# A change to a kernel

A Trainium2 kernel in Tile for eight cores. Each change is traced through the code before it is run; then its result is given, and at the end why.

## The inputs

From the reference program:

~~~python
kernel_name = 'mk_prb_d1_jaxref_r4_b65854'
~~~

The reference program's inputs, by name, type and shape, before any split over the cores:

~~~text
L0_attn_x: bfloat16 [2, 2048, 512]
L0_attn_in_proj_w: bfloat16 [2048, 512]
L0_attn_conv_w: bfloat16 [1024, 4]
L0_attn_conv_b: bfloat16 [1024]
L0_attn_x_proj_w: bfloat16 [1296, 1024]
L0_attn_dt_proj_w: bfloat16 [16, 16]
L0_attn_dt_proj_b: bfloat16 [16]
L0_attn_A_log: bfloat16 [16]
L0_attn_D: bfloat16 [16]
L0_attn_out_proj_w: bfloat16 [512, 1024]
L0_ffn_w1: bfloat16 [1408, 512]
L0_ffn_w2: bfloat16 [1408, 512]
L0_ffn_w3: bfloat16 [512, 1408]
~~~

## The kernel

This version passes the check below. Lines that stand in the diff are not repeated here, as marked.

~~~python
import numpy as np
import ml_dtypes
from concourse import mybir
import concourse.bass as bass
BF = mybir.dt.bfloat16
F32 = mybir.dt.float32
AF = mybir.ActivationFunctionType
OP = mybir.AluOpType
PS = bass.MemoryType.PSUM
AX = mybir.AxisListType
# ... lines 11 to 16 stand in the diff
        "L0_attn_out_proj_w": eight,
    }
def _consts():
    bf = ml_dtypes.bfloat16
# ... lines 21 to 28 stand in the diff
    lsel = np.zeros((8, 512), np.float32)
    for e in range(2):
        for c in range(4):
            lsel[e * 4 + c, c * 128:(c + 1) * 128] = 1.0
    pc = np.zeros((8, 8), np.float32)
    for rank in range(8):
        q = rank % 4
        pc[rank, 0] = 1.0 if q > 0 else 0.0
        for j in range(3):
# ... lines 38 to 129 stand in the diff
                V.bn_stats(out=st[:, t, :], in_=xt[:, t, :])
# ... lines 131 to 138 stand in the diff
                V.tensor_scalar(xn[:, t, :], xt[:, t, :], mv[:, t, 0:1], rstd[:, t:t + 1], OP.subtract, OP.mult)
            xT = P.tile([128, 4, 512], BF, name="xT")
            xTh = P.tile([128, 4, 4], BF, name="xTh")
            for hf in range(2):
                pt = SM.tile([128, 4, 256], BF, name="pt", tag="s")
                for t in range(2):
# ... lines 145 to 151 stand in the diff
            V.tensor_copy(xTh[:], pt[:])
            gs = P.tile([128, 4], F32, name="gs")
            V.memset(gs[:], 0.0)
            junk = P.tile([88, 1408], BF, name="junk", tag="t_xd2")
            for i in range(2):
                A.activation(junk[:, 0:1024].rearrange("p (a b) -> p a b", a=2), nat12[:, 2 * i:2 * i + 2, :], AF.Abs,
                             accum_out=gs[0:88, i:i + 1])
            A.activation(junk[0:64, :], nat3[:], AF.Abs, accum_out=gs[0:64, 2:3])
            bcast(e_gam[:], gs[:])
            mwx = P.tile([128, 8, 128], BF, name="mwx", tag="t_f1")
            mwbc = P.tile([128, 32, 8], BF, name="mwbc")
            pt = SM.tile([128, 8, 32], BF, name="pt", tag="s")
            for kt in range(8):
                T.transpose(pt[:, kt, :], natbc[:, kt * 128:(kt + 1) * 128], ident[0:32, 0:32])
            A.copy(mwbc[:].rearrange("p i k -> p k i"), pt[:])
            bcast(e_wbc[:], mwbc[:].rearrange("p a b -> p (a b)"))
            pt = SM.tile([128, 8, 128], BF, name="pt", tag="s")
            for kt in range(8):
# ... lines 170 to 296 stand in the diff
            T.matmul(pcs[:, 1, :], lhsT=ones[:], rhs=af, start=True, stop=True)
            pct = SM.tile([16, 512], F32, name="pct", tag="s")
            for c in range(4):
# ... lines 300 to 323 stand in the diff
                for g in range(2):
                    gs_ = slice(g * 512, (g + 1) * 512)
                    pm = MM.tile([128, 512], F32, name="pm", tag="m")
                    for kt in range(8):
                        T.matmul(pm[:], lhsT=xbr[:, kt, t * 128:(t + 1) * 128], rhs=wxv[:, 4 * g:4 * g + 4, kt, :],
# ... lines 329 to 377 stand in the diff
                    for kt in range(4):
                        T.matmul(p_[:], lhsT=w12v[:, :, kt, w_, j], rhs=xT[:, kt, :], start=kt == 0, stop=kt == 3)
# ... lines 380 to 401 stand in the diff
            ew = P.tile([128, 3, 16], F32, name="ew")
            V.tensor_scalar(ew[:, 0, :], Tj[1], pcb[:, 4:5], pcb[:, 1:2], OP.mult, OP.add)
            V.scalar_tensor_tensor(ew[:, 0, :], Tj[2], pcb[:, 5:6], ew[:, 0, :], OP.mult, OP.add)
            V.tensor_scalar(ew[:, 1, :], Tj[2], pcb[:, 5:6], pcb[:, 2:3], OP.mult, OP.add)
# ... lines 406 to 446 stand in the diff
~~~

## The check

Each version is built for the chip and then run in the instruction-level simulator with its race detector on. The run must end, and the outputs must be finite and agree with the reference within bounds. A version can fail by a data race, a semaphore race, a deadlock, NaN or inf, wrong values, a read of memory that it has not written, or a refusal by the build. The simulator fills memory that was never written with NaN and refuses most reads of bytes that still belong to an earlier tile. Tile gives a tile its slot at its first write; tiles of one tag take their slots in the order in which the code first writes them, while other ready work may be reordered; a deadlock over slots is found when the kernel is built.

## Change 1, to the kernel above

~~~diff
--- before.py
+++ after.py
@@ -11,6 +11,7 @@
 def input_shard_spec():
     eight = (("core_a", "core_b", "hbm"), None)
     return {
+        "L0_attn_in_proj_w": eight,
         "L0_ffn_w1": eight,
         "L0_ffn_w2": eight,
         "L0_ffn_w3": eight,
@@ -21,8 +22,6 @@
     k = np.arange(128)
     tri = (k[:, None] <= k[None, :]).astype(np.float32)
     cbf = np.concatenate([np.eye(128, dtype=np.float32), tri], axis=1).astype(bf)
-    m = np.arange(1024)
-    hpind = (np.arange(16)[:, None] == (m // 64)[None, :]).astype(bf)
     col = np.arange(2048) // 128
     r = np.arange(64)
     ind = np.where(((r % 32)[:, None] == col[None, :]) & (r % 32 < 16)[:, None], -1.0, 0.0).astype(bf)
@@ -38,92 +37,98 @@
             pc[rank, 1 + j] = 0.0 if j < q else -30000.0
         pc[rank, 4] = 1.0 if q > 1 else 0.0
         pc[rank, 5] = 1.0 if q > 2 else 0.0
-    return tri, cbf, hpind, ind, lsel.astype(bf), pc
+    return tri, cbf, ind, lsel.astype(bf), pc
 def kernel(tc, ins, outs):
     nc = tc.nc
     out = outs[0].rearrange("b s d -> (b s) d")
     x = ins["L0_attn_x"].rearrange("b s d -> (b s) d")
     win, wxp = ins["L0_attn_in_proj_w"], ins["L0_attn_x_proj_w"]
-    tri_d, cbf_d, hpind_d, ind_d, lsel_d, pc_d = (nc.inline_tensor(a, name=n) for a, n in zip(
-        _consts(), ("k_tri", "k_cbf", "k_hpind", "k_ind", "k_lsel", "k_pc")))
+    tri_d, cbf_d, ind_d, lsel_d, pc_d = (nc.inline_tensor(a, name=n) for a, n in zip(
+        _consts(), ("k_tri", "k_cbf", "k_ind", "k_lsel", "k_pc")))
     stg = nc.dram_tensor("stg", [8, 128, 1056], BF)
     cst_d = nc.dram_tensor("cst_d", [2, 16, 512], BF)
     V, A, G, T, S = nc.vector, nc.scalar, nc.gpsimd, nc.tensor, nc.sync
+    def heads(ap, n=8):
+        return ap.rearrange("p (h q) -> p h q", h=n)
+    def over(ap, n=8):
+        return ap.unsqueeze(2).to_broadcast([128, n, 64])
     with (
         tc.tile_pool(name="P", bufs=1) as P,
         tc.tile_pool(name="W", bufs=2) as W,
         tc.tile_pool(name="mm", bufs=5, space=PS) as MM,
         tc.tile_pool(name="sm", bufs=3, space=PS) as SM,
     ):
-        e_winx = P.tile([128, 8, 512], BF, name="e_winx", tag="t_winx")
-        e_winz = P.tile([128, 8, 512], BF, name="e_winz", tag="t_winz")
+        e_win = [P.tile([128, 8, 512], BF, name=f"e_win{i}", tag=f"t_win{i}") for i in range(2)]
         e_wx = P.tile([128, 8, 1024], BF, name="e_wx", tag="t_wx")
         e_wbc = P.tile([128, 8, 256], BF, name="e_wbc", tag="t_m3")
         e_w12 = P.tile([128, 8, 1408], BF, name="e_w12")
         e_w3o = P.tile([128, 8, 1216], BF, name="e_w3o")
         e_gam = P.tile([128, 8, 4], F32, name="e_gam")
         outg = nc.dram_tensor("outg", [4, 8, 128, 512], BF)
-        shared = [e_winx[:], e_winz[:], e_wx[:], e_wbc[:], e_w12[:], e_w3o[:], e_gam[:], stg[:], outg[:]]
-        with tc.collective(replica_groups=[list(range(8))], shared_outs=shared, sems=12) as cc:
+        shared = [e_win[0][:], e_win[1][:], e_wx[:], e_wbc[:], e_w12[:], e_w3o[:], e_gam[:], stg[:], outg[:]]
+        with (
+            tc.collective(replica_groups=[list(range(8))], shared_outs=shared, sems=12) as cc,
+            tc.manual_schedule(engines={mybir.EngineType.PE}),
+        ):
             sems = list(cc.sems)
             def bcast(dst, src, acq=None, pat="R p f -> S p R f"):
                 s = sems.pop(0)
                 inc = cc.remote_dma_broadcast_einops(dst, src, remote_sem=s, repeat=pat)
                 cc.wait_inc(s, inc, acquire=[dst if acq is None else acq])
+            A.preload_act_table_set("natural_log_exp_and_others")
             pid = S.partition_id()
-            xt = P.tile([128, 5, 512], BF, name="xt")
-            V.memset(xt[:, 4, :], 0.0)
             natw = P.tile([128, 2, 512], BF, name="natw")
             cbf = P.tile([128, 256], BF, name="cbf")
             ident, trib = cbf[:, 0:128], cbf[:, 128:256]
             A.dma_start(out=cbf[:], in_=cbf_d[:, :])
-            S.dma_start(out=natw[:, 0, :], in_=win[bass.ds(pid * 128, 128), :])
-            S.dma_start(out=xt[:, 0:4, :], in_=x[bass.ds(pid * 512, 512), :].rearrange("(t p) d -> p t d", p=128))
+            A.dma_start(out=natw[:], in_=win.rearrange("(i p) d -> p i d", p=128))
+            nat12 = P.tile([88, 4, 512], BF, name="nat12", tag="t_m0")
+            nat3 = P.tile([64, 1408], BF, name="nat3", tag="t_xd1")
+            nato = P.tile([64, 1024], BF, name="nato")
+            xt = P.tile([128, 5, 512], BF, name="xt")
+            V.memset(xt[:, 4, :], 0.0)
+            xr = x[bass.ds(pid * 512, 512), :].rearrange("(t p) d -> p t d", p=128)
+            S.dma_start(out=xt[:, 0:2, :], in_=xr[:, 0:2])
+            S.dma_start(out=xt[:, 2:4, :], in_=xr[:, 2:4])
             S.dma_start(out=xt[0:3, 4, :], in_=x[bass.ds((pid * 512 + 4093) % 4096, 3), :])
             pcb = P.tile([128, 8], F32, name="pcb")
             S.dma_start(out=pcb[:], in_=pc_d[bass.ds(pid, 1), :].to_broadcast([128, 8]))
-            S.dma_start(out=natw[:, 1, :], in_=win[bass.ds(pid * 128 + 1024, 128), :])
-            nat12 = P.tile([88, 4, 512], BF, name="nat12", tag="t_m0")
-            nat3 = P.tile([64, 1408], BF, name="nat3", tag="t_xd1")
-            nato = P.tile([64, 1024], BF, name="nato")
             A.dma_start(out=nat12[:, 0:2, :], in_=ins["L0_ffn_w1"].rearrange("(b p) d -> p b d", p=88))
             A.dma_start(out=nat12[:, 2:4, :], in_=ins["L0_ffn_w2"].rearrange("(b p) d -> p b d", p=88))
             A.dma_start(out=nat3[:], in_=ins["L0_ffn_w3"][:, :])
             natx = P.tile([128, 1024], BF, name="natx", tag="t_f0")
             natbc = P.tile([32, 1024], BF, name="natbc", tag="t_f2")
+            S.dma_start(out=natbc[:], in_=wxp[bass.ds(pid * 32 + 1040, 32), :])
             S.dma_start(out=natx[:], in_=wxp[bass.ds(pid * 128, 128), :])
-            S.dma_start(out=natbc[:], in_=wxp[bass.ds(pid * 32 + 1040, 32), :])
             wdt = P.tile([16, 1024], BF, name="wdt")
-            S.dma_start(out=wdt[:], in_=wxp[1024:1040, :])
             dtwT = P.tile([16, 16], BF, name="dtwT")
             cwb = P.tile([128, 8, 4], BF, name="cwb")
             cbb = P.tile([128, 8], BF, name="cbb")
             rows = P.tile([128, 48], BF, name="rows")
             with nc.allow_non_contiguous_dma(reason="small weights"):
-                S.dma_start(out=dtwT[:], in_=ins["L0_attn_dt_proj_w"].rearrange("h r -> r h"))
                 S.dma_start(out=cwb[:], in_=ins["L0_attn_conv_w"].rearrange("(m p) k -> p m k", p=128))
                 S.dma_start(out=cbb[:], in_=ins["L0_attn_conv_b"][:].rearrange("(m p) -> p m", p=128))
+                S.dma_start(out=wdt[:], in_=wxp[1024:1040, :])
+                S.dma_start(out=dtwT[:], in_=ins["L0_attn_dt_proj_w"].rearrange("h r -> r h"))
             for i, nm in enumerate(("L0_attn_dt_proj_b", "L0_attn_A_log", "L0_attn_D")):
-                A.dma_start(out=rows[:, i * 16:(i + 1) * 16], in_=ins[nm][:].partition_broadcast(128))
-            A.dma_start(out=nato[:], in_=ins["L0_attn_out_proj_w"][:, :])
+                S.dma_start(out=rows[:, i * 16:(i + 1) * 16], in_=ins[nm][:].partition_broadcast(128))
+            S.dma_start(out=nato[:], in_=ins["L0_attn_out_proj_w"][:, :])
             tri = P.tile([128, 128], F32, name="tri")
-            A.dma_start(out=tri[:], in_=tri_d[:, :])
+            S.dma_start(out=tri[:], in_=tri_d[:, :])
             ones = P.tile([128, 128], F32, name="ones")
-            G.memset(ones[:], 1.0)
-            hpind = P.tile([16, 1024], BF, name="hpind")
-            A.dma_start(out=hpind[:], in_=hpind_d[:, :])
+            V.memset(ones[:], 1.0)
             rx = P.tile([72, 2048], BF, name="rx")
-            A.dma_start(out=rx[0:64, :], in_=ind_d[:, :])
+            S.dma_start(out=rx[0:64, :], in_=ind_d[:, :])
             lx = P.tile([72, 512], BF, name="lx")
             V.memset(lx[:], 0.0)
-            A.dma_start(out=lx[64:72, :], in_=lsel_d[:, :])
-            for i, e_w in enumerate((e_winx, e_winz)):
+            S.dma_start(out=lx[64:72, :], in_=lsel_d[:, :])
+            for i in range(2):
                 pt = SM.tile([128, 512], BF, name="pt", tag="s")
                 for kt in range(4):
                     T.transpose(pt[:, kt * 128:(kt + 1) * 128], natw[:, i, kt * 128:(kt + 1) * 128], ident)
                 mw = P.tile([128, 512], BF, name=f"mw{i}")
-                A.copy(mw[:], pt[:])
-                bcast(e_w[:], mw[:])
+                V.tensor_copy(mw[:], pt[:])
+                bcast(e_win[i][:], mw[:])
             st = P.tile([128, 5, 6], F32, name="st")
             mv = P.tile([128, 5, 2], F32, name="mv")
             for t in range(5):
@@ -131,8 +136,8 @@
                 V.bn_aggr(out=mv[:, t, :], in_=st[:, t, :])
             rstd = P.tile([128, 5], F32, name="rstd")
             V.tensor_scalar(rstd[:], mv[:, :, 1], 1e-5, None, OP.add)
-            A.activation(rstd[:], rstd[:], AF.Sqrt)
-            V.reciprocal(rstd[:], rstd[:])
+            A.activation(rstd[:], rstd[:], AF.Ln)
+            A.activation(rstd[:], rstd[:], AF.Exp, scale=-0.5)
             V.tensor_scalar(rstd[:, 4:5], rstd[:, 4:5], pcb[:, 0:1], None, OP.mult)
             xn = P.tile([128, 5, 512], BF, name="xn", tag="t_m2")
             for t in range(5):
@@ -145,7 +150,7 @@
                     for kt in range(4):
                         T.transpose(pt[:, kt, t * 128:(t + 1) * 128],
                                     xn[:, hf * 2 + t, kt * 128:(kt + 1) * 128], ident)
-                V.tensor_copy(xT[:, :, hf * 256:(hf + 1) * 256], pt[:])
+                (A.copy if hf else V.tensor_copy)(xT[:, :, hf * 256:(hf + 1) * 256], pt[:])
             pt = SM.tile([128, 4, 4], BF, name="pt", tag="s")
             for kt in range(4):
                 T.transpose(pt[:, kt, :], xn[0:4, 4, kt * 128:(kt + 1) * 128], ident[0:4, 0:4])
@@ -170,127 +175,115 @@
                 T.transpose(pt[:, kt, :], natx[:, kt * 128:(kt + 1) * 128], ident)
             A.copy(mwx[:], pt[:])
             bcast(e_wx[:], mwx[:].rearrange("p a b -> p (a b)"))
-            dtW = P.tile([128, 8, 16], BF, name="dtW")
-            pw = SM.tile([128, 8, 16], F32, name="pw", tag="s")
-            for kt in range(8):
-                T.matmul(pw[:, kt, :], lhsT=wdt[:, kt * 128:(kt + 1) * 128], rhs=dtwT[:], start=True, stop=True)
-            V.tensor_copy(dtW[:], pw[:])
             cw = P.tile([128, 8, 4], F32, name="cw")
             cb = P.tile([128, 8], F32, name="cb")
             rowf = P.tile([128, 48], F32, name="rowf")
             V.tensor_copy(cw[:], cwb[:])
             V.tensor_copy(cb[:], cbb[:])
             V.tensor_copy(rowf[:], rows[:])
-            Drow = P.tile([128, 1024], BF, name="Drow")
-            G.tensor_copy(Drow[:].rearrange("p (h q) -> p h q", h=16),
-                          rowf[:, 32:48].unsqueeze(2).to_broadcast([128, 16, 64]))
-            ph = SM.tile([128, 8, 4], F32, name="ph", tag="s")
-            for m in range(8):
-                for kt in range(4):
-                    T.matmul(ph[:, m, :], lhsT=e_winx[:, m, kt * 128:(kt + 1) * 128], rhs=xTh[:, kt, :],
-                             start=kt == 0, stop=kt == 3)
-            xh = P.tile([128, 8, 4], BF, name="xh")
-            A.copy(xh[:], ph[:])
+            def wi(z, m, kt):
+                return e_win[m % 2][:, z * 4 + m // 2, kt * 128:(kt + 1) * 128]
+            xb = P.tile([128, 8, 520], BF, name="xb", tag="t_m1")
             xbr = P.tile([128, 8, 512], BF, name="xbr", tag="t_xbr")
-            for m in range(8):
-                pm = MM.tile([128, 512], F32, name="pm", tag="m")
-                for kt in range(4):
-                    T.matmul(pm[:], lhsT=e_winx[:, m, kt * 128:(kt + 1) * 128], rhs=xT[:, kt, :],
-                             start=kt == 0, stop=kt == 3)
-                xb = W.tile([128, 520], BF, name="xb", tag="b1k", bufs=4)
-                A.copy(xb[:, 4:516], pm[:])
-                V.tensor_copy(xb[:, 1:4], xh[:, m, 0:3])
-                acc = W.tile([128, 512], F32, name="acc", tag="f2k", bufs=3)
-                V.tensor_scalar(acc[:], xb[:, 1:513], cw[:, m, 0:1], None, OP.mult)
-                for k in range(1, 4):
-                    V.scalar_tensor_tensor(acc[:], xb[:, 1 + k:513 + k], cw[:, m, k:k + 1], acc[:], OP.mult, OP.add)
-                A.activation(xbr[:, m, :], acc[:], AF.Silu, bias=cb[:, m:m + 1])
             sz = P.tile([128, 8, 512], BF, name="sz")
-            for m in range(8):
-                pm = MM.tile([128, 512], F32, name="pm", tag="m")
-                for kt in range(4):
-                    T.matmul(pm[:], lhsT=e_winz[:, m, kt * 128:(kt + 1) * 128], rhs=xT[:, kt, :],
-                             start=kt == 0, stop=kt == 3)
-                A.activation(sz[:, m, :], pm[:], AF.Silu)
+            dtW = P.tile([128, 8, 16], BF, name="dtW")
+            for par in range(2):
+                ph = SM.tile([128, 4, 4], F32, name="ph", tag="s")
+                for i in range(4):
+                    for kt in range(4):
+                        T.matmul(ph[:, i, :], lhsT=wi(0, 2 * i + par, kt), rhs=xTh[:, kt, :], start=kt == 0, stop=kt == 3)
+                V.tensor_copy(xb[:, par:8:2, 1:4], ph[:, :, 0:3])
+                for i in range(4):
+                    m = 2 * i + par
+                    pm = MM.tile([128, 512], F32, name="pm", tag="m")
+                    for kt in range(4):
+                        T.matmul(pm[:], lhsT=wi(0, m, kt), rhs=xT[:, kt, :], start=kt == 0, stop=kt == 3)
+                    A.copy(xb[:, m, 4:516], pm[:])
+                    acc = W.tile([128, 512], F32, name="acc", tag="f2k", bufs=3)
+                    A.activation(acc[:], pm[:], AF.Identity, scale=cw[:, m, 3:4], bias=cb[:, m:m + 1])
+                    for k in range(3):
+                        V.scalar_tensor_tensor(acc[:], xb[:, m, 1 + k:513 + k], cw[:, m, k:k + 1], acc[:], OP.mult, OP.add)
+                    A.activation(xbr[:, m, :], acc[:], AF.Silu)
+                    pm = MM.tile([128, 512], F32, name="pm", tag="m")
+                    for kt in range(4):
+                        T.matmul(pm[:], lhsT=wi(1, m, kt), rhs=xT[:, kt, :], start=kt == 0, stop=kt == 3)
+                    A.activation(sz[:, m, :], pm[:], AF.Silu)
+            pw = SM.tile([128, 8, 16], F32, name="pw", tag="s")
+            for kt in range(8):
+                T.matmul(pw[:, kt, :], lhsT=wdt[:, kt * 128:(kt + 1) * 128], rhs=dtwT[:], start=True, stop=True)
+            V.tensor_copy(dtW[:], pw[:])
             gsum = P.tile([128, 4], F32, name="gsum")
+            thr = P.tile([128, 4], F32, name="thr")
+            nthr = P.tile([128, 4], F32, name="nthr")
             V.tensor_reduce(gsum[:], e_gam[:].rearrange("p r k -> p k r"), AX.X, OP.add)
             pg = SM.tile([128, 4], F32, name="pg", tag="s")
             T.matmul(pg[:], lhsT=ones[:], rhs=gsum[:], start=True, stop=True)
-            thr = P.tile([128, 4], F32, name="thr")
-            nthr = P.tile([128, 4], F32, name="nthr")
             V.tensor_scalar(thr[:], pg[:], 1.0 / 720896.0, 1e-8, OP.mult, OP.add)
             V.tensor_scalar(nthr[:], thr[:], -0.5, None, OP.mult)
             V.tensor_scalar(thr[:], thr[:], 0.5, None, OP.mult)
-            q12 = P.tile([88, 4, 512], BF, name="q12", tag="t_m1")
+            q12 = P.tile([88, 4, 512], BF, name="q12", tag="t_win1")
             q3 = P.tile([64, 1408], BF, name="q3", tag="t_xd0")
-            for i in range(2):
-                w_ = nat12[:, 2 * i:2 * i + 2, :]
-                q_ = q12[:, 2 * i:2 * i + 2, :]
-                V.tensor_scalar(q_, w_, thr[0:88, i:i + 1], None, OP.is_gt)
-                V.scalar_tensor_tensor(q_, w_, nthr[0:88, i:i + 1], q_, OP.is_lt, OP.subtract)
-            V.tensor_scalar(q3[:], nat3[:], thr[0:64, 2:3], None, OP.is_gt)
-            V.scalar_tensor_tensor(q3[:], nat3[:], nthr[0:64, 2:3], q3[:], OP.is_lt, OP.subtract)
-            mw12 = P.tile([128, 16, 4, 2, 11], BF, name="mw12", tag="t_xd2")
-            for hf in range(2):
-                pt = SM.tile([128, 2, 352], BF, name="pt", tag="s")
-                for k in range(2):
-                    kt = hf * 2 + k
-                    for a in range(4):
-                        T.transpose(pt[:, k, a * 88:(a + 1) * 88], q12[:, a, kt * 128:(kt + 1) * 128], ident[0:88, 0:88])
-                    V.tensor_scalar(mw12[:, :, kt].rearrange("p i w j -> p w i j"),
-                                    pt[:, k, :].rearrange("p (w i j) -> p w i j", w=2, i=16), -1.0, None, OP.mult)
-            bcast(e_w12[:], mw12[:].rearrange("p a b c d -> p (a b c d)"))
-            mw3o = P.tile([128, 19, 64], BF, name="mw3o", tag="t_xd3")
-            q3v = q3[:].rearrange("p (h j) -> p j h", j=11)
-            pt = SM.tile([128, 11, 64], BF, name="pt", tag="s")
-            for j in range(11):
-                T.transpose(pt[:, j, :], q3v[:, j], ident[0:64, 0:64])
-            V.tensor_scalar(mw3o[:, 0:11, :], pt[:], -0.5, None, OP.mult)
-            pt = SM.tile([128, 8, 64], BF, name="pt", tag="s")
-            for j in range(8):
-                T.transpose(pt[:, j, :], nato[:, j * 128:(j + 1) * 128], ident[0:64, 0:64])
-            V.tensor_copy(mw3o[:, 11:19, :], pt[:])
-            bcast(e_w3o[:], mw3o[:].rearrange("p a b -> p (a b)"))
+            def quant12():
+                for i in range(2):
+                    w_ = nat12[:, 2 * i:2 * i + 2, :]
+                    q_ = q12[:, 2 * i:2 * i + 2, :]
+                    V.tensor_scalar(q_, w_, thr[0:88, i:i + 1], None, OP.is_gt)
+                    V.scalar_tensor_tensor(q_, w_, nthr[0:88, i:i + 1], q_, OP.is_lt, OP.subtract)
+                mw12 = P.tile([128, 16, 4, 2, 11], BF, name="mw12", tag="t_xd2")
+                for hf in range(2):
+                    pt = SM.tile([128, 2, 352], BF, name="pt", tag="s")
+                    for k in range(2):
+                        kt = hf * 2 + k
+                        for a in range(4):
+                            T.transpose(pt[:, k, a * 88:(a + 1) * 88], q12[:, a, kt * 128:(kt + 1) * 128],
+                                        ident[0:88, 0:88])
+                        V.tensor_scalar(mw12[:, :, kt].rearrange("p i w j -> p w i j"),
+                                        pt[:, k, :].rearrange("p (w i j) -> p w i j", w=2, i=16), -1.0, None, OP.mult)
+                bcast(e_w12[:], mw12[:].rearrange("p a b c d -> p (a b c d)"))
+            def quant3():
+                V.tensor_scalar(q3[:], nat3[:], thr[0:64, 2:3], None, OP.is_gt)
+                V.scalar_tensor_tensor(q3[:], nat3[:], nthr[0:64, 2:3], q3[:], OP.is_lt, OP.subtract)
+                mw3o = P.tile([128, 19, 64], BF, name="mw3o", tag="t_xd3")
+                q3v = q3[:].rearrange("p (h j) -> p j h", j=11)
+                pt = SM.tile([128, 11, 64], BF, name="pt", tag="s")
+                for j in range(11):
+                    T.transpose(pt[:, j, :], q3v[:, j], ident[0:64, 0:64])
+                V.tensor_scalar(mw3o[:, 0:11, :], pt[:], -0.5, None, OP.mult)
+                pt = SM.tile([128, 8, 64], BF, name="pt", tag="s")
+                for j in range(8):
+                    T.transpose(pt[:, j, :], nato[:, j * 128:(j + 1) * 128], ident[0:64, 0:64])
+                A.copy(mw3o[:, 11:19, :], pt[:])
+                bcast(e_w3o[:], mw3o[:].rearrange("p a b -> p (a b)"))
+            wxv = e_wx[:].rearrange("p r (k c) -> p r k c", k=8)
+            wbcv = e_wbc[:].rearrange("p r (i k) -> p (r i) k", k=8)
+            kord = (0, 2, 4, 6, 1, 3, 5, 7)
             pd = SM.tile([128, 4, 16], F32, name="pd", tag="s")
             for t in range(4):
-                for kt in range(8):
+                for kt in kord:
                     T.matmul(pd[:, t, :], lhsT=xbr[:, kt, t * 128:(t + 1) * 128], rhs=dtW[:, kt, :],
                              start=kt == 0, stop=kt == 7)
-            wxv = e_wx[:].rearrange("p r (k c) -> p r k c", k=8)
-            wbcv = e_wbc[:].rearrange("p r (i k) -> p (r i) k", k=8)
+            v = P.tile([128, 4, 16], F32, name="v")
+            V.tensor_tensor(v[:], pd[:], rowf[:, 0:16].unsqueeze(1).to_broadcast([128, 4, 16]), OP.add)
+            av = P.tile([128, 4, 16], F32, name="av")
+            nA = P.tile([128, 16], F32, name="nA")
+            A.activation(nA[:], rowf[:, 16:32], AF.Exp)
+            A.activation(av[:], v[:], AF.Abs)
+            A.activation(av[:], av[:], AF.Exp, scale=-1.0)
+            A.activation(av[:], av[:], AF.Ln, bias=1.0)
+            dt = P.tile([128, 4, 16], F32, name="dt")
+            V.scalar_tensor_tensor(dt[:], v[:], 0.0, av[:], OP.max, OP.add)
+            a_ = P.tile([128, 4, 16], F32, name="a_")
+            V.scalar_tensor_tensor(a_[:], dt[:], -1.0, nA[:].unsqueeze(1).to_broadcast([128, 4, 16]), OP.mult, OP.mult)
             bc = []
             for i in range(2):
                 pm = MM.tile([128, 512], F32, name="pm", tag="m")
-                for kt in range(8):
+                for kt in kord:
                     T.matmul(pm[:], lhsT=wbcv[:, i * 128:(i + 1) * 128, kt], rhs=xbr[:, kt, :],
                              start=kt == 0, stop=kt == 7)
                 t_ = P.tile([128, 512], BF, name=f"bc{i}")
                 A.copy(t_[:], pm[:])
                 bc.append(t_)
             BT, CT = bc
-            Btok = P.tile([128, 4, 128], BF, name="Btok")
-            pt = SM.tile([128, 4, 128], BF, name="pt", tag="s")
-            for c in range(4):
-                T.transpose(pt[:, c, :], BT[:, c * 128:(c + 1) * 128], ident)
-            V.tensor_copy(Btok[:], pt[:])
-            Gm = P.tile([128, 4, 128], BF, name="Gm")
-            pgm = SM.tile([128, 4, 128], F32, name="pgm", tag="s")
-            for c in range(4):
-                cs_ = slice(c * 128, (c + 1) * 128)
-                T.matmul(pgm[:, c, :], lhsT=BT[:, cs_], rhs=CT[:, cs_], start=True, stop=True)
-            V.tensor_tensor(Gm[:], pgm[:], trib.unsqueeze(1).to_broadcast([128, 4, 128]), OP.mult)
-            v = P.tile([128, 4, 16], F32, name="v")
-            V.tensor_tensor(v[:], pd[:], rowf[:, 0:16].unsqueeze(1).to_broadcast([128, 4, 16]), OP.add)
-            av = P.tile([128, 4, 16], F32, name="av")
-            A.activation(av[:], v[:], AF.Abs)
-            A.activation(av[:], av[:], AF.Exp, scale=-1.0)
-            A.activation(av[:], av[:], AF.Ln, bias=1.0)
-            dt = P.tile([128, 4, 16], F32, name="dt")
-            V.scalar_tensor_tensor(dt[:], v[:], 0.0, av[:], OP.max, OP.add)
-            nA = P.tile([128, 16], F32, name="nA")
-            A.activation(nA[:], rowf[:, 16:32], AF.Exp)
-            a_ = P.tile([128, 4, 16], F32, name="a_")
-            V.scalar_tensor_tensor(a_[:], dt[:], -1.0, nA[:].unsqueeze(1).to_broadcast([128, 4, 16]), OP.mult, OP.mult)
             pcs = SM.tile([128, 2, 64], F32, name="pcs", tag="s")
             af = a_[:].rearrange("p c h -> p (c h)")
             T.matmul(pcs[:, 0, :], lhsT=tri[:], rhs=af, start=True, stop=True)
@@ -300,24 +293,33 @@
                 T.matmul(pct[:, c * 128:(c + 1) * 128], lhsT=a_[:, c, :], rhs=tri[:], start=True, stop=True)
             cs = P.tile([128, 2, 64], F32, name="cs")
             V.tensor_copy(cs[:], pcs[:])
-            wdec = P.tile([128, 64], F32, name="wdec")
-            V.tensor_tensor(wdec[:], cs[:, 1, :], cs[:, 0, :], OP.subtract)
-            A.activation(wdec[:], wdec[:], AF.Exp)
-            dch = P.tile([128, 4, 16], F32, name="dch")
-            A.activation(dch[:].rearrange("p c h -> p (c h)"), cs[:, 1, :], AF.Exp)
-            msg = P.tile([128, 1056], BF, name="msg")
-            V.tensor_reduce(msg[:, 1024:1056].bitcast(F32), cs[:, 1, :].rearrange("p (c h) -> p h c", c=4), AX.X, OP.add)
             V.tensor_copy(lx[0:16, :], pct[:])
             V.tensor_tensor(lx[32:48, :], pct[:], lx[0:16, :], OP.subtract)
-            ecs = P.tile([16, 512], BF, name="ecs")
-            A.activation(ecs[:], pct[:], AF.Exp)
             S.dma_start(out=cst_d[0], in_=lx[0:16, :])
             S.dma_start(out=cst_d[1], in_=lx[32:48, :])
             for e in range(2):
                 S.dma_start(out=rx[64 + 4 * e:68 + 4 * e, :].rearrange("c (h l) -> c h l", h=16),
                             in_=cst_d[e].rearrange("h (c l) -> c h l", c=4))
-            Xdt, Xw, DX = [], [], []
-            for t in range(4):
+            wdec = P.tile([128, 64], F32, name="wdec")
+            V.tensor_tensor(wdec[:], cs[:, 1, :], cs[:, 0, :], OP.subtract)
+            A.activation(wdec[:], wdec[:], AF.Exp)
+            wdt_ = P.tile([128, 64], F32, name="wdt_")
+            V.tensor_tensor(wdt_[:], wdec[:], dt[:].rearrange("p c h -> p (c h)"), OP.mult)
+            dch = P.tile([128, 4, 16], F32, name="dch")
+            A.activation(dch[:].rearrange("p c h -> p (c h)"), cs[:, 1, :], AF.Exp)
+            ecs = P.tile([128, 64], F32, name="ecs")
+            A.activation(ecs[:], cs[:, 0, :], AF.Exp)
+            msg = P.tile([128, 1056], BF, name="msg")
+            V.tensor_reduce(msg[:, 1024:1056].bitcast(F32), cs[:, 1, :].rearrange("p (c h) -> p h c", c=4), AX.X, OP.add)
+            pch = P.tile([128, 4, 16], F32, name="pch")
+            V.tensor_copy(pch[:, 1, :], cs[:, 1, 0:16])
+            for c in range(2, 4):
+                V.tensor_tensor(pch[:, c, :], pch[:, c - 1, :], cs[:, 1, (c - 1) * 16:c * 16], OP.add)
+            A.activation(pch[:, 1:4, :], pch[:, 1:4, :], AF.Exp)
+            Drow = P.tile([128, 1024], BF, name="Drow")
+            G.tensor_copy(heads(Drow[:], 16), over(rowf[:, 32:48], 16))
+            Xdt, Xw, DX, F, M = [], [], [], [None], []
+            def x_proj(t):
                 xd = P.tile([128, 1024], BF, name=f"xd{t}", tag=f"t_xd{t}")
                 xw = P.tile([128, 1024], BF, name=f"xw{t}", tag=f"t_xw{t}")
                 dx = P.tile([128, 1024], BF, name=f"dx{t}")
@@ -329,49 +331,42 @@
                                  start=kt == 0, stop=kt == 7)
                     xp = W.tile([128, 512], BF, name="xp", tag="b1k", bufs=4)
                     A.copy(xp[:], pm[:])
-                    V.tensor_tensor(xd[:, gs_].rearrange("p (h q) -> p h q", h=8), pm[:].rearrange("p (h q) -> p h q", h=8),
-                                    dt[:, t, 8 * g:8 * g + 8].unsqueeze(2).to_broadcast([128, 8, 64]), OP.mult)
-                    G.tensor_tensor(xw[:, gs_].rearrange("p (h q) -> p h q", h=8),
-                                    xd[:, gs_].rearrange("p (h q) -> p h q", h=8),
-                                    wdec[:, t * 16 + 8 * g:t * 16 + 8 * g + 8].unsqueeze(2).to_broadcast([128, 8, 64]), OP.mult)
+                    hs = slice(t * 16 + 8 * g, t * 16 + 8 * g + 8)
+                    V.tensor_tensor(heads(xw[:, gs_]), heads(pm[:]), over(wdt_[:, hs]), OP.mult)
+                    V.tensor_tensor(heads(xd[:, gs_]), heads(pm[:]), over(dt[:, t, 8 * g:8 * g + 8]), OP.mult)
                     G.tensor_tensor(dx[:, gs_], xp[:], Drow[:, gs_], OP.mult)
                 Xdt.append(xd)
                 Xw.append(xw)
                 DX.append(dx)
-            F = [None]
-            for c in range(4):
+            def state(c):
                 dst = msg[:, 0:1024] if c == 3 else P.tile([128, 1024], BF, name=f"F{c + 1}", tag=f"t_f{c}")[:]
                 for g in range(2):
                     gs_ = slice(g * 512, (g + 1) * 512)
                     pm = MM.tile([128, 512], F32, name="pm", tag="m")
                     T.matmul(pm[:], lhsT=Btok[:, c, :], rhs=Xw[c][:, gs_], start=True, stop=True)
                     if c == 0:
-                        V.tensor_copy(dst[:, gs_], pm[:])
+                        A.copy(dst[:, gs_], pm[:])
                     else:
                         tmp = W.tile([128, 512], F32, name="ftmp", tag="f2k", bufs=3)
-                        V.tensor_tensor(tmp[:].rearrange("p (h q) -> p h q", h=8),
-                                        F[c][:, gs_].rearrange("p (h q) -> p h q", h=8),
-                                        dch[:, c, 8 * g:8 * g + 8].unsqueeze(2).to_broadcast([128, 8, 64]), OP.mult)
+                        G.tensor_tensor(heads(tmp[:]), heads(F[c][:, gs_]), over(dch[:, c, 8 * g:8 * g + 8]), OP.mult)
                         V.tensor_tensor(dst[:, gs_], tmp[:], pm[:], OP.add)
                 F.append(dst)
-            bcast(stg[:], msg[:], pat="R p f -> S R p f")
-            M = []
-            for c in range(4):
-                mt = P.tile([128, 2048], BF, name=f"M{c}", tag=f"t_m{c}")
-                for g in range(4):
-                    gs_ = slice(g * 512, (g + 1) * 512)
-                    pm = MM.tile([128, 512], F32, name="pm", tag="m")
-                    T.matmul(pm[:], lhsT=lx[:, c * 128:(c + 1) * 128], rhs=rx[:, gs_], start=True, stop=True)
-                    r_ = W.tile([128, 512], F32, name="r_", tag="f2k", bufs=3)
-                    A.activation(r_[:], pm[:], AF.Relu, scale=-1.0)
-                    l_ = W.tile([128, 512], BF, name="l_", tag="b1k", bufs=4)
-                    A.activation(l_[:], r_[:], AF.Exp, scale=-1.0)
-                    V.tensor_tensor(mt[:, gs_].rearrange("p (h l) -> p h l", h=4), l_[:].rearrange("p (h l) -> p h l", h=4),
-                                    Gm[:, c, :].unsqueeze(1).to_broadcast([128, 4, 128]), OP.mult)
-                M.append(mt)
+            def scores(i):
+                c, g = divmod(i, 4)
+                if g == 0:
+                    M.append(P.tile([128, 2048], BF, name=f"M{c}", tag=f"t_m{(0, 2, 3, 1)[c]}"))
+                gs_ = slice(g * 512, (g + 1) * 512)
+                pm = MM.tile([128, 512], F32, name="pm", tag="m")
+                T.matmul(pm[:], lhsT=lx[:, c * 128:(c + 1) * 128], rhs=rx[:, gs_], start=True, stop=True)
+                r_ = W.tile([128, 512], F32, name="r_", tag="f2k", bufs=3)
+                A.activation(r_[:], pm[:], AF.Relu, scale=-1.0)
+                l_ = W.tile([128, 512], BF, name="l_", tag="b1k", bufs=4)
+                A.activation(l_[:], r_[:], AF.Exp, scale=-1.0)
+                V.tensor_tensor(heads(M[c][:, gs_], 4), heads(l_[:], 4),
+                                Gm[:, c, :].unsqueeze(1).to_broadcast([128, 4, 128]), OP.mult)
             hid = P.tile([128, 11, 512], BF, name="hid", tag="t_wx")
             w12v = e_w12[:].rearrange("p r (i k w j) -> p (r i) k w j", k=4, w=2, j=11)
-            for j in range(11):
+            def ffn(j):
                 p1 = MM.tile([128, 512], F32, name="pm", tag="m")
                 p2 = MM.tile([128, 512], F32, name="pm", tag="m")
                 for w_, p_ in ((0, p1), (1, p2)):
@@ -380,22 +375,36 @@
                 th = W.tile([128, 512], BF, name="th", tag="b1k", bufs=4)
                 A.activation(th[:], p1[:], AF.Tanh, scale=0.5)
                 V.scalar_tensor_tensor(hid[:, j, :], th[:], 1.0, p2[:], OP.add, OP.mult)
-            YdS = P.tile([128, 8, 512], BF, name="YdS", tag="t_winx")
-            EsS = P.tile([128, 8, 512], BF, name="EsS", tag="t_winz")
-            for j in range(8):
-                py = MM.tile([128, 512], F32, name="pm", tag="m")
-                for c in range(4):
-                    cs_ = slice(c * 128, (c + 1) * 128)
-                    T.matmul(py[:, cs_], lhsT=DX[c][:, j * 128:(j + 1) * 128], rhs=ident, start=True, stop=False,
-                             skip_group_check=True)
-                    for h2 in range(2):
-                        h = 2 * j + h2
-                        T.matmul(py[64 * h2:64 * h2 + 64, cs_], lhsT=Xdt[c][:, h * 64:(h + 1) * 64],
-                                 rhs=M[c][:, h * 128:(h + 1) * 128], start=False, stop=True, skip_group_check=True)
-                V.tensor_tensor(YdS[:, j, :], py[:], sz[:, j, :], OP.mult)
-                pe = MM.tile([128, 512], F32, name="pm", tag="m")
-                T.matmul(pe[:], lhsT=hpind[:, j * 128:(j + 1) * 128], rhs=ecs[:], start=True, stop=True)
-                V.tensor_tensor(EsS[:, j, :], pe[:], sz[:, j, :], OP.mult)
+            x_proj(0)
+            Btok = P.tile([128, 4, 128], BF, name="Btok")
+            pt = SM.tile([128, 4, 128], BF, name="pt", tag="s")
+            for c in range(4):
+                T.transpose(pt[:, c, :], BT[:, c * 128:(c + 1) * 128], ident)
+            A.copy(Btok[:], pt[:])
+            Gm = P.tile([128, 4, 128], BF, name="Gm")
+            pgm = SM.tile([128, 4, 128], F32, name="pgm", tag="s")
+            for c in range(4):
+                cs_ = slice(c * 128, (c + 1) * 128)
+                T.matmul(pgm[:, c, :], lhsT=BT[:, cs_], rhs=CT[:, cs_], start=True, stop=True)
+            V.tensor_tensor(Gm[:], pgm[:], trib.unsqueeze(1).to_broadcast([128, 4, 128]), OP.mult)
+            quant12()
+            x_proj(1)
+            state(0)
+            quant3()
+            x_proj(2)
+            state(1)
+            for i in range(3):
+                scores(i)
+            x_proj(3)
+            state(2)
+            for i in range(3, 6):
+                scores(i)
+            ffn(0)
+            state(3)
+            bcast(stg[:], msg[:], pat="R p f -> S R p f")
+            for j in range(1, 11):
+                ffn(j)
+                scores(5 + j)
             sin = P.tile([128, 3, 1056], BF, name="sin")
             S.dma_start(out=sin[:], in_=stg[bass.ds((pid // 4) * 4, 3), :, :].rearrange("r p f -> p r f"))
             Tj = [sin[:, j, 1024:1056].bitcast(F32) for j in range(3)]
@@ -406,41 +415,78 @@
             V.tensor_scalar(ew[:, 2, :], Tj[2], 0.0, pcb[:, 3:4], OP.mult, OP.add)
             A.activation(ew[:], ew[:], AF.Exp)
             Sc = [P.tile([128, 1024], BF, name=f"S{c}", tag=f"t_xw{c}") for c in range(4)]
-            def hp(ap):
-                return ap.rearrange("p (h q) -> p h q", h=16)
-            def bch(ap):
-                return ap.unsqueeze(2).to_broadcast([128, 16, 64])
-            t0 = W.tile([128, 1024], F32, name="t0")
-            t1 = W.tile([128, 1024], F32, name="t0")
-            V.tensor_tensor(hp(t0[:]), hp(sin[:, 0, 0:1024]), bch(ew[:, 0, :]), OP.mult)
-            G.tensor_tensor(hp(t1[:]), hp(sin[:, 1, 0:1024]), bch(ew[:, 1, :]), OP.mult)
-            V.tensor_tensor(t0[:], t0[:], t1[:], OP.add)
-            t2 = W.tile([128, 1024], F32, name="t0")
-            G.tensor_tensor(hp(t2[:]), hp(sin[:, 2, 0:1024]), bch(ew[:, 2, :]), OP.mult)
-            V.tensor_tensor(Sc[0][:], t0[:], t2[:], OP.add)
+            for g in range(2):
+                gs_ = slice(g * 512, (g + 1) * 512)
+                hg = slice(8 * g, 8 * g + 8)
+                tj = []
+                for j in range(3):
+                    t_ = W.tile([128, 512], F32, name="t0", tag="f2s", bufs=6)
+                    (G if j == 1 else V).tensor_tensor(heads(t_[:]), heads(sin[:, j, gs_]), over(ew[:, j, hg]), OP.mult)
+                    tj.append(t_)
+                V.tensor_tensor(tj[0][:], tj[0][:], tj[2][:], OP.add)
+                V.tensor_tensor(Sc[0][:, gs_], tj[0][:], tj[1][:], OP.add)
             for c in range(1, 4):
-                t_ = W.tile([128, 1024], F32, name="t0")
-                V.tensor_tensor(hp(t_[:]), hp(Sc[0][:]) if c == 1 else hp(pf[:]), bch(dch[:, c - 1, :]), OP.mult)
-                V.tensor_tensor(Sc[c][:], t_[:], F[c], OP.add)
-                pf = t_
+                for g in range(2):
+                    gs_ = slice(g * 512, (g + 1) * 512)
+                    E = V if g == 0 or c == 1 else G
+                    t_ = W.tile([128, 512], F32, name="t0", tag="f2s", bufs=6)
+                    E.tensor_tensor(heads(t_[:]), heads(Sc[0][:, gs_]), over(pch[:, c, 8 * g:8 * g + 8]), OP.mult)
+                    E.tensor_tensor(Sc[c][:, gs_], t_[:], F[c][:, gs_], OP.add)
             Yg = P.tile([128, 8, 512], BF, name="Yg", tag="t_xbr")
-            for j in range(8):
-                po = MM.tile([128, 512], F32, name="pm", tag="m")
-                for c in range(4):
-                    cs_ = slice(c * 128, (c + 1) * 128)
-                    T.matmul(po[:, cs_], lhsT=Sc[c][:, j * 128:(j + 1) * 128], rhs=CT[:, cs_], start=True, stop=True)
-                yt = W.tile([128, 512], BF, name="yt", tag="b1k", bufs=4)
-                V.tensor_tensor(yt[:], po[:], EsS[:, j, :], OP.mult)
-                V.tensor_tensor(Yg[:, j, :], yt[:], YdS[:, j, :], OP.add)
             w3v = e_w3o[:].rearrange("p r (j i) -> p j r i", j=19)
             outv = out.rearrange("(r t p) d -> t r p d", t=4, p=128)
-            for t in range(4):
+            YX = []
+            YXall = P.tile([128, 4, 1024], BF, name="yx", tag="t_win0")
+            def y_off(c):
+                yx = YXall[:, c, :]
+                for g in range(2):
+                    gs_ = slice(g * 512, (g + 1) * 512)
+                    po = MM.tile([128, 512], F32, name="pm", tag="m")
+                    T.matmul(po[:], lhsT=CT[:, c * 128:(c + 1) * 128], rhs=Sc[c][:, gs_], start=True, stop=True)
+                    yt = W.tile([128, 512], BF, name="yt", tag="b1k", bufs=4)
+                    V.tensor_tensor(heads(yt[:]), heads(po[:]), over(ecs[:, c * 16 + 8 * g:c * 16 + 8 * g + 8]), OP.mult)
+                    G.tensor_tensor(yx[:, gs_], yt[:], DX[c][:, gs_], OP.add)
+                YX.append(yx)
+            def y_all(c):
+                cs_ = slice(c * 128, (c + 1) * 128)
+                for hf in range(2):
+                    py = MM.tile([128, 4, 128], F32, name="py", tag="m")
+                    for jj in range(4):
+                        j = 4 * hf + jj
+                        T.matmul(py[:, jj, :], lhsT=YX[c][:, j * 128:(j + 1) * 128], rhs=ident, start=True, stop=False,
+                                 skip_group_check=True)
+                        for h2 in range(2):
+                            h = 2 * j + h2
+                            T.matmul(py[64 * h2:64 * h2 + 64, jj, :], lhsT=Xdt[c][:, h * 64:(h + 1) * 64],
+                                     rhs=M[c][:, h * 128:(h + 1) * 128], start=False, stop=True, skip_group_check=True)
+                    V.tensor_tensor(Yg[:, 4 * hf:4 * hf + 4, cs_], py[:], sz[:, 4 * hf:4 * hf + 4, cs_], OP.mult)
+            PO = []
+            def ffn_down(t):
                 po = MM.tile([128, 512], F32, name="pm", tag="m")
                 for j in range(11):
                     T.matmul(po[:], lhsT=hid[:, j, t * 128:(t + 1) * 128], rhs=w3v[:, j], start=j == 0, stop=False)
+                PO.append(po)
+            def o_proj(t):
+                po = PO[t]
                 for j in range(8):
                     T.matmul(po[:], lhsT=Yg[:, j, t * 128:(t + 1) * 128], rhs=w3v[:, 11 + j], start=False, stop=j == 7)
                 o_ = W.tile([128, 512], BF, name="o_", tag="b1k", bufs=4)
                 V.tensor_tensor(o_[:], po[:], xt[:, t, :], OP.add)
                 bcast(outg[t], o_[:], pat="R p f -> S R p f")
                 S.dma_start(out=outv[t], in_=outg[t])
+            y_off(0)
+            ffn_down(0)
+            y_off(1)
+            y_all(0)
+            ffn_down(1)
+            y_off(2)
+            y_all(1)
+            o_proj(0)
+            ffn_down(2)
+            y_off(3)
+            y_all(2)
+            o_proj(1)
+            ffn_down(3)
+            y_all(3)
+            o_proj(2)
+            o_proj(3)
~~~

### Trace

1. The diff, hunk by hunk.
 - Spec: `L0_attn_in_proj_w` becomes sharded by eight.
 - Constants: `hpind` is dropped.
 - Prologue: `e_winx`/`e_winz` become `e_win[0..1]` (tags `t_win0`, `t_win1`), PE gets `tc.manual_schedule`, loads change queues, and `natw` is one load.
 - Norm: Sqrt plus reciprocal becomes Ln then Exp with scale -0.5; half of the `xT` copy goes to ScalarE.
 - In-projection: `wi(z, m, kt)` indexing, `xb` is one tile [128,8,520] on `t_m1`, and the last conv tap with its bias moves to ScalarE.
 - Quantisation: `q12` moves to `t_win1`; `q3` stays on `t_xd0`; the work goes into `quant12()` and `quant3()`, called later.
 - Scan: `wdt_`, `pch` and `ecs` [128,64] appear; loops become `x_proj`, `state`, `scores`, `ffn`, interleaved; M tags are permuted.
 - Tail: `Sc` in halves, `YXall` on `t_win0`, and `y_off`, `y_all`, `ffn_down`, `o_proj` interleaved on five `mm` slots.

2. Does the new weight layout index the right blocks? Core r now loads its own 256 rows, so `natw[:, i]` is global block 2r+i, and `bcast(e_win[i][:], mw[:])` puts it at `e_win[i][:, r]`. `wi` asks for block 8z+m through i = m%2, r = 4z + m//2. For z=0, m=0: i=0, r=0, block 0. For z=0, m=5: i=1, r=2, block 5. For z=1, m=7: i=1, r=7, block 15. All three equal 8z+m.

3. Is the convolution still the same sum? Before, taps 0..3 read `xb[1+k:513+k]` and the bias came in Silu. Now `A.activation(acc[:], pm[:], AF.Identity, scale=cw[:, m, 3:4], bias=cb[:, m:m + 1])` gives tap 3 (offset 4, which is `pm` itself) plus bias, and `range(3)` adds the others. The halo columns 1..3 come from `V.tensor_copy(xb[:, par:8:2, 1:4], ph[:, :, 0:3])`: par=1 gives m = 1,3,5,7, which matches `2 * i + par`. The value agrees, apart from tap 3 being unrounded.

4. Semaphores: `sems=12`. The broadcasts number two for `e_win`, then `e_gam`, `e_wbc`, `e_wx`, `e_w12`, `e_w3o`, `stg`, and four for `outg`: 12. Each pops a fresh one, so no wait shares a semaphore.

5. Tag `t_win1`: `e_win[1]` then `q12`. The first write of `q12` is in `quant12()`, after all `wi` matmuls, which stand earlier on PE and do not need `q12`. Its slot can come free. `t_win0` holds `e_win[0]` then `YXall`, in the same way.

6. Tags `t_xd0` to `t_xd3` now matter, since `x_proj` and the quantisers were interleaved. The allocation is `bufs=1`, and a slot is given at first write, in the order in which the code writes. The order of calls printed is `x_proj(0)`, `Btok`/`Gm`, `quant12()`, `x_proj(1)`, `state(0)`, `quant3()`.
 - `t_xd2`: `junk`, then `mw12` in `quant12()`, then xd2 in `x_proj(2)`. This order is safe.
 - `t_xd3`: `mw3o` in `quant3()`, then xd3 in `x_proj(3)`. Also safe.
 - `t_xd1`: `nat3`, then xd1 in `x_proj(1)`. The last read of `nat3` is in `quant3()`, which the code places after `x_proj(1)`. So xd1 must wait for the two Vector instructions of `quant3()` that read `nat3`.
 - `t_xd0`: `q3 = P.tile([64, 1408], BF, name="q3", tag="t_xd0")` stands before `x_proj(0)`, but nothing writes it there. Its first writer is `V.tensor_scalar(q3[:], nat3[:], thr[0:64, 2:3], None, OP.is_gt)` inside `quant3()`. The first writer of xd0 is `V.tensor_tensor(heads(xd[:, gs_]), heads(pm[:]), ...)` in `x_proj(0)`, earlier in the code.

7. So is the single slot of `t_xd0` given to xd0 first, and who must finish before `q3` gets it? xd0 is kept as `Xdt[0]`, whose reader is `T.matmul(py[64 * h2:64 * h2 + 64, jj, :], lhsT=Xdt[c][:, h * 64:(h + 1) * 64], ...)` in `y_all(0)`. Until those matmuls finish, xd0 holds the slot and the first write of `q3` waits.

8. Can `y_all(0)` run without `q3`? PE is under `tc.manual_schedule(engines={mybir.EngineType.PE})`, so its instructions keep the code's order. `quant3()` issues `T.transpose(pt[:, j, :], q3v[:, j], ident[0:64, 0:64])` eleven times, all before `y_all(0)`. The transposes need `q3`; `q3` needs xd0 released; the release needs `y_all(0)`; `y_all(0)` stands behind the transposes on PE. This is a cycle. Before the change `q3` was written ahead of the `x_proj` loop, so the order on the tag was `q3` then xd0 and no such cycle stood.

9. Could reordering save it? Vector work may be reordered, but tiles of one tag are first written in code order, so `q3` cannot move ahead of xd0. Even if PE could be relaxed, xd1 waits for `nat3`, which is released only by the same blocked writes; `x_proj(1)` would then keep its `pm` slots, and the PE order is what is printed. Nothing closes the suspicion.

10. Remaining places, briefly. `scores(i)` covers 0..2, 3..5 and 6..15 (`5 + j`, j=1..10): 16 trips. M tags: M0 on `t_m0` after `nat12`, M1 on `t_m2` after `xn`, M2 on `t_m3` after `e_wbc`, M3 on `t_m1` after `xb`; all earlier users are finished by earlier code.

11. The `mm` slots in the tail: `PO[0]` is held from `ffn_down(0)` to `o_proj(0)`, with `PO[1]` joining; at most two are held while three are transient. With slots taken from the free ones, no trip needs a sixth.

12. GpSimd operands: `G.tensor_tensor(heads(tmp[:]), heads(F[c][:, gs_]), over(dch...))` and the add into `yx` read SBUF only, so the Trainium skill's PSUM page rule that GpSimd cannot touch PSUM is kept. In `y_all` each `jj` starts with a full 128-row matmul and its accumulations follow before the next start; the same page's clearing of the bits by a later start leaves finished sums intact.

13. `pch` holds running sums for c=1..3 before Exp, and `Sc[c] = Sc[0]*pch + F[c]` equals the earlier recurrence, since F[c] is already the accumulated local state. No value fault is seen.

14. Weighing: the cycle over `t_xd0` is certain on every schedule that the printed rules allow, and is met when slots are allotted, before any simulation. The forecast is a deadlock found at build: `q3` waits for xd0, whose release stands on PE behind transposes that need `q3`.

Verdict before the run: it deadlocks (chance of passing: 5 in 100).

### Result

The version deadlocked.

~~~text
concourse.bass_interp.DeadlockException: Deadlock detected!
Tile q3_477 (needed by I-692, InstTensorScalarPtr from kernel.py::244) is waiting for a slot of tag 't_xd0' of pool 'P' (bufs=1); all of that tag's slots are held by xd0_580.
Tile xd1_654 (needed by I-669, InstTensorTensor from kernel.py::336) is waiting for a slot of tag 't_xd1' of pool 'P' (bufs=1); all of that tag's slots are held by nat3_126.
If the tiles on a line above must be live at the same time, raise bufs= for their tag or give some of them another tag.
Core 0, ins I-693, InstTensorScalarPtr from kernel.py::245 deadlocked waiting for instruction I-692, InstTensorScalarPtr from kernel.py::244 to complete in instruction I-693
Core 0, ins I-696, InstMatmult from kernel.py::250 deadlocked waiting for instruction I-693, InstTensorScalarPtr from kernel.py::245 to complete in instruction I-696
Core 0, ins I-697, InstMatmult from kernel.py::250 deadlocked waiting for instruction I-693, InstTensorScalarPtr from kernel.py::245 to complete in instruction I-697
Core 0, ins I-697, InstMatmult from kernel.py::250 deadlocked waiting for instruction I-696, InstMatmult from kernel.py::250 to start in instruction I-697
Core 0, ins I-698, InstMatmult from kernel.py::250 deadlocked waiting for instruction I-696, InstMatmult from kernel.py::250 to start in instruction I-698
Core 0, ins I-699, InstMatmult from kernel.py::250 deadlocked waiting for instruction I-698,
~~~

## Trying a fix

Steps 6 to 8 found this: I-692 is the first write of q3, waiting for xd0_580 on t_xd0, and the transposes from I-696 follow I-693. I-669 shows step 6's xd1, waiting for nat3_126. Tags t_xd2 and t_xd3 next pass to an x_proj after quant3().

~~~diff
--- before.py
+++ after.py
@@ -84,5 +84,5 @@
             A.dma_start(out=natw[:], in_=win.rearrange("(i p) d -> p i d", p=128))
             nat12 = P.tile([88, 4, 512], BF, name="nat12", tag="t_m0")
-            nat3 = P.tile([64, 1408], BF, name="nat3", tag="t_xd1")
+            nat3 = P.tile([64, 1408], BF, name="nat3", tag="t_xd3")
             nato = P.tile([64, 1024], BF, name="nato")
             xt = P.tile([128, 5, 512], BF, name="xt")
@@ -223,5 +223,5 @@
             V.tensor_scalar(thr[:], thr[:], 0.5, None, OP.mult)
             q12 = P.tile([88, 4, 512], BF, name="q12", tag="t_win1")
-            q3 = P.tile([64, 1408], BF, name="q3", tag="t_xd0")
+            q3 = P.tile([64, 1408], BF, name="q3", tag="t_xd2")
             def quant12():
                 for i in range(2):
~~~

First writes become junk, mw12, q3, xd2 on t_xd2 and nat3, mw3o, xd3 on t_xd3; each tile's last reader stands before the next writer. t_xd2 stays at 2816 bytes per partition, t_xd3 grows from 2432 to 2816, and t_xd0 and t_xd1 shrink to 2048, so space is no risk. q3 now waits for the broadcast of mw12, which needs nothing later. A fault hidden in the reordered tail is the main remaining risk. Chance of passing: 85 in 100.

The patched version passed the check.

The run confirms that the two tag moves close the wait; the patched version was not run on a chip. The patch cures the fault and keeps the interleaving. It gives up one overlap: `q3` cannot be written until the broadcast of `mw12` has read its slot. Calling `quant3()` before `x_proj(0)` is another place, untried, and would give up part of the interleaving. Neither tag move was run alone.

## Why change 1 failed

The check's slot rule decides the case: a slot goes to the first tile written and stays with it through its last use, and tiles of one tag keep the code's order. Before the change, all writes and transposes of `q3`, and the last reads of `nat3`, stood ahead of the x-projection loop, so both slots came free before xd0 and xd1 needed them.

On a chip. The build stops while the instructions are being ordered, so no program exists and nothing reaches a chip.

The trace in hindsight. The forecast was right. Steps 6 to 8 decided it, and the message bears them out. The link through `y_all(0)` comes from the code. Recounted: 12 broadcasts for 12 semaphores, 16 `scores` trips, eleven `q3` transposes, at most two held `PO` tiles. The aside in step 9 about relaxing PE was not run. The failing build stopped before any value was compared, so it does not test steps 2, 3 and 13; the patched version leaves those lines as they are and passed, which bears them out.

To carry over. When a change moves first writes or last reads against each other, list the first writes of each tag anew in call order. Then check that the last reader of the tile that holds a slot does not wait, through its data or through an engine's fixed order, for an instruction that needs the later tile waiting for that slot.
